# A change to a kernel

A Trainium2 kernel in raw Bass. Each change is traced through the code before it is run; then its result is given, and at the end why.

## The inputs

From the reference program:

~~~python
kernel_name = 'mk_decoder_postln_d2_seqx_r4_7d8794'
~~~

The reference program's inputs, by name, type and shape:

~~~text
x: float32 [32, 100, 256]
ctx_1024: float32 [32, 361, 256]
mask_Bx1xSxS2_ik1: int32 [32, 1, 100, 361]
L0_attn_Wq: float32 [256, 1024]
L0_attn_bq: float32 [1024]
L0_attn_Wk: float32 [256, 1024]
L0_attn_bk: float32 [1024]
L0_attn_Wv: float32 [256, 1024]
L0_attn_bv: float32 [1024]
L0_attn_Wo: float32 [1024, 256]
L0_attn_bo: float32 [256]
L0_xattn_Wq: float32 [256, 256]
L0_xattn_Wk: float32 [256, 256]
L0_xattn_Wv: float32 [256, 256]
L0_xattn_Wo: float32 [256, 256]
L0_xattn_bo: float32 [256]
L0_ffn_weight: float32 [256, 256]
L0_ffn_bias: float32 [256]
L1_attn_Wk: float32 [256, 256]
L1_attn_Wq: float32 [256, 256]
L1_attn_Wv: float32 [256, 256]
L1_attn_Wu: float32 [256, 256]
L1_attn_kln_w: float32 [16]
L1_attn_kln_b: float32 [16]
L1_attn_qln_w: float32 [16]
L1_attn_qln_b: float32 [16]
L1_xattn_Wq: float32 [256, 256]
L1_xattn_bq: float32 [256]
L1_xattn_Wk: float32 [256, 256]
L1_xattn_bk: float32 [256]
L1_xattn_Wv: float32 [256, 256]
L1_xattn_bv: float32 [256]
L1_xattn_Wo: float32 [256, 256]
L1_xattn_bo: float32 [256]
L1_ffn_gate_w: float32 [256, 32]
L1_ffn_shared_gate_w: float32 [256, 512]
L1_ffn_shared_up_w: float32 [256, 512]
L1_ffn_shared_down_w: float32 [512, 256]
L1_ffn_routed_gate_w: float32 [32, 256, 512]
L1_ffn_routed_up_w: float32 [32, 256, 512]
L1_ffn_routed_down_w: float32 [32, 512, 256]
~~~

## The kernel

This version passes the check below. Parts that the changes do not touch are left out, as marked.

~~~python
from contextlib import ExitStack
import numpy as np
import concourse.bass as bass
from concourse import mybir
F32 = mybir.dt.float32
BF16 = mybir.dt.bfloat16
I32 = mybir.dt.int32
ALU = mybir.AluOpType
ACT = mybir.ActivationFunctionType
AX = mybir.AxisListType
P = 128
B = 32
S = 100
# ... lines 14 to 16 left out
KEYS = [(0, 128), (128, 128), (256, 105)]
# ... lines 18 to 27 left out
        self.sem, self.per, self.unit = place.sem(name), per, unit
        self.credit, self.start = credit, credit * unit + one
    def at(self, i, n):
        assert -self.credit <= n <= self.per, (n, self.credit, self.per)
        return self.sem, i * (self.per * self.unit) + (n * self.unit + self.start)
# ... lines 33 to 39 left out
        self.eng, self.turns, self.sem, self.i, self.per, self.n = eng, turns, sem, i, per, 0
# ... lines 41 to 83 left out
def tanh_attention(nc, x, xT, Wq, bq, Wk, bk, Wv, bv, Wo, bo, out):
    H, HD = 16, 64
    U = 4
# ... lines 87 to 89 left out
    with ExitStack() as ctx:
# ... lines 91 to 108 left out
        pT = a.sb("pT", [S, 2, H, S])
# ... lines 110 to 122 left out
        tr = a.psum("tr")
# ... lines 124 to 131 left out
        v_done = Event(a, "v_done", 2 * U, 3)
# ... lines 133 to 138 left out
        tr_done = Event(a, "tr_done", 2 * U, 2)
# ... lines 140 to 188 left out
        def _(pool):
# ... lines 190 to 195 left out
            with pool.Fori(0, G) as g:
                chain = Chain(pool, turns, pool_step, g, U * NORM_STEPS)
                def causal(u):
                    for r in range(4):
                        stand(pool, turns, *exp_done.at(g, 4 * u + r + 1))
                        heads = pT[:, u % 2, 4 * r:4 * r + 4, :]
# ... lines 202 to 218 left out
        def _(pe):
            open_all(pe, proj_done, sc_done, pv_done, tr_done, yo_done)
            pe.wait_ge(w_in, 16 * LOADS)
            pe.wait_ge(setup, 5)
            def group(m, side):
# ... lines 224 to 256 left out
                def values(u):
                    pe.wait_ge(*v_done.at(g, 2 * u + 2))
                    for r in range(4):
                        pe.wait_ge(*p_done.at(g, 4 * u + r + 1))
                        pe.wait_ge(*o_done.at(g, 4 * u + r - 1))
                        for j in range(4):
                            h = 4 * r + j
                            mm = pe.matmul(pv[r % 2][0:S, j * VW:(j + 1) * VW], pT[:, u % 2, h, :], v[:, u % 2, h, :],
                                           start=True, stop=True)
                        mm.then_inc(pv_done.sem, 1)
                def turn(u):
                    for t in range(2):
                        pe.wait_ge(*o_done.at(g, 4 * u + 2 * t + 2))
                        pe.wait_ge(*oT_done.at(g, 2 * u + t))
                        for j in range(4):
                            c = 4 * t + j
                            mm = pe.transpose(tr[:, j * S:(j + 1) * S], o[:, u % 2, c * P:(c + 1) * P], ident[0:S, 0:S])
                        mm.then_inc(tr_done.sem, 1)
# ... lines 275 to 283 left out
                for u in range(U):
# ... lines 285 to 287 left out
                    if u >= 1:
                        turn(u - 1)
# ... lines 290 to 292 left out
                turn(U - 1)
# ... lines 294 to 298 left out
        def _(act):
            open_all(act, qk_done, v_done, exp_done, oT_done, y_done)
            act.wait_ge(w_in, 16 * LOADS)
            act.wait_ge(setup, 5)
            with act.Fori(0, G) as g:
# ... lines 304 to 314 left out
                def tanh_v(u):
                    act.wait_ge(*pv_done.at(g, 4 * u - 4))
                    for hf in range(2):
                        act.wait_ge(*vpre_done.at(g, 2 * u + hf + 1))
                        act.activation(v[:, u % 2, 8 * hf:8 * hf + 8, 0:HD],
                                       vpre[:, u % 2, 512 * hf:512 * hf + 512].rearrange("p (h d) -> p h d", d=HD),
                                       ACT.Tanh).then_inc(v_done.sem, 1)
                def exps(u):
                    for r in range(4):
                        act.wait_ge(*sc_done.at(g, 4 * u + r + 1))
                        act.activation(pT[:, u % 2, 4 * r:4 * r + 4, :].rearrange("p h s -> p (h s)"),
                                       sc[r % 2][0:S, 0:4 * S], ACT.Exp, scale=HD ** -0.5).then_inc(exp_done.sem, 1)
                def copy_turned(u):
                    act.wait_ge(*yo_done.at(g, u - 1))
                    for t in range(2):
                        act.wait_ge(*tr_done.at(g, 2 * u + t + 1))
                        act.activation(oT[:, u % 2, 4 * t:4 * t + 4, :].rearrange("p c s -> p (c s)"),
                                       tr[:, 0:4 * S], ACT.Copy).then_inc(oT_done.sem, 1)
# ... lines 333 to 338 left out
                for u in range(U):
# ... lines 340 to 342 left out
                    if u >= 1:
                        copy_turned(u - 1)
                        tanh_y(u - 1)
                copy_turned(U - 1)
                tanh_y(U - 1)
        @block.vector
        def _(dve):
            open_all(dve, vpre_done, rec_done, o_done, ypre_done, z_done, st_done, mv_done)
            dve.wait_ge(w_in, 16 * LOADS)
            with dve.Fori(0, G) as g:
                def bias_v(u):
                    for hf in range(2):
                        dve.wait_ge(*v_done.at(g, 2 * u + hf - 3))
# ... lines 356 to 358 left out
                def normalise(u):
                    dve.wait_ge(*tr_done.at(g, 2 * u - 2))
# ... lines 361 to 387 left out
def cross_attention(nc, x, cT, mask, parity, WqT, WkT, WvT, WoT, bo, out):
    H, HD = 16, 16
    NK = len(KEYS)
    with ExitStack() as ctx:
# ... lines 392 to 408 left out
        vm = a.sb("vm", [P, 2, NK, H, 2 * HD])
# ... lines 410 to 414 left out
        pT = a.sb("pT", [P, 2, NK, 4 * S])
# ... lines 416 to 424 left out
        tr = [a.psum(f"tr{n}") for n in range(2)]
# ... lines 426 to 439 left out
        v_done = Event(a, "v_done", 3)
# ... lines 441 to 446 left out
        tr_done = Event(a, "tr_done", 4 * NK, 3 * NK)
        ca_done = Event(a, "ca_done", 2 * NK)
        cd_done = Event(a, "cd_done", 2 * NK)
# ... lines 450 to 464 left out
        def lag(m, u, r, steps):
            return (m, u, r - steps) if r >= steps else (*prev(m, u), r - steps + 4)
# ... lines 467 to 564 left out
        def _(pe):
            open_all(pe, proj_done, sc_done, tr_done, ov_done, yo_done)
            pe.wait_ge(w_in, 16 * LOADS)
            pe.wait_ge(setup, 4)
            def turn_x(m, u):
                n = 2 * m + u
                pe.wait_ge(*xq_in[u].at(m, 1))
                pe.wait_ge(*z_done.at(n, -2))
                pe.wait_ge(*v_done.at(n, 0))
                for k in range(KD):
                    mm = pe.transpose(proj[:, k * S:(k + 1) * S], xq[:, u, k * P:(k + 1) * P], ident[0:S, 0:S])
                mm.then_inc(proj_done.sem, 1)
            def project_q(m, u):
                n = 2 * m + u
                pe.wait_ge(*xT_done.at(n, 1))
                for c in range(KD):
                    for k in range(KD):
                        mm = pe.matmul(proj[:, c * S:(c + 1) * S], wq[:, k, c * P:(c + 1) * P], xT[:, k * S:(k + 1) * S],
                                       start=(k == 0), stop=(k == KD - 1))
                mm.then_inc(proj_done.sem, 1)
            def project_k(m, u, c):
                n = 2 * m + u
                if c == 0:
                    pe.wait_ge(*cT_in[u].at(m, 1))
                    pe.wait_ge(*qm_done.at(n, 1))
                else:
                    pe.wait_ge(*kT_done.at(n, 1))
                for k in range(KD):
                    mm = pe.matmul(proj[:, 0:S2], wk[:, k, c * P:(c + 1) * P], cTs[:, u, k, :],
                                   start=(k == 0), stop=(k == KD - 1))
                mm.then_inc(proj_done.sem, 1)
            def project_v(m, u, t):
                n = 2 * m + u
                k0, kn = KEYS[t]
                if t == 0:
                    pe.wait_ge(*kT_done.at(n, 2))
                else:
                    pe.wait_ge(*v_done.at(n, t))
                for k in range(KD):
                    mm = pe.matmul(proj[0:kn, 0:D], cTs[:, u, k, k0:k0 + kn], wv[:, k, :],
                                   start=(k == 0), stop=(k == KD - 1))
                mm.then_inc(proj_done.sem, 1)
            def scores(m, u, r):
                n = 2 * m + u
                if r == 0:
                    pe.wait_ge(*qm_done.at(n, 1))
                    pe.wait_ge(*kT_done.at(n, 2))
                pe.wait_ge(*mx_done.at(n, 4 * r))
                for j in range(4):
                    rows = slice(32 * j, 32 * j + 32)
                    c, e = r // 2, r % 2
                    pe.matmul(sc[j][0:S, 0:S2], qm[rows, u, e, c * S:(c + 1) * S], kT[rows, u, c, :],
                              start=True, stop=True).then_inc(sc_done.sem, 1)
            def turn(m, u, r, t):
                n = 2 * m + u
                f = NK * r + t
                if t == 0:
                    pe.wait_ge(*pn_done.at(n, r + 1))
                pe.wait_ge(*(cd_done if f % 2 else ca_done).at(n, f // 2))
                k0, kn = KEYS[t]
                for j in range(4):
                    mm = pe.transpose(tr[f % 2][0:kn, j * S:(j + 1) * S], p[:, r, j, k0:k0 + kn], ident[0:S, 0:S])
                mm.then_inc(tr_done.sem, 1)
            def values(m, u, r):
                n = 2 * m + u
                c, e = r // 2, r % 2
                if r == 0:
                    pe.wait_ge(*v_done.at(n, 3))
                    pe.wait_ge(*oT_done.at(n, 0))
                for done in (ca_done, cd_done):
                    last = max(f for f in range(NK * r, NK * r + NK) if (f % 2 == 1) == (done is cd_done))
                    pe.wait_ge(*done.at(n, last // 2 + 1))
                for t, (k0, kn) in enumerate(KEYS):
                    for j in range(4):
                        h = 8 * c + 2 * j + e
                        mm = pe.matmul(ov[32 * j:32 * j + 32, c * S:(c + 1) * S],
                                       vm[0:kn, u, t, h, :], pT[0:kn, r % 2, t, j * S:(j + 1) * S],
                                       start=(t == 0 and e == 0), stop=(t == NK - 1 and e == 1))
                mm.then_inc(ov_done.sem, 1)
            def project_out(m, u, ahead):
                n = 2 * m + u
                pe.wait_ge(*oT_done.at(n, 1))
                pe.wait_ge(*z_done.at(n, 0))
                if ahead:
                    pe.wait_ge(*v_done.at(n + 1, 3))
                for k in range(KD):
                    mm = pe.matmul(proj[0:S, 0:D], oT[:, u, k * S:(k + 1) * S], wo[:, k, :], start=(k == 0), stop=(k == KD - 1))
                mm.then_inc(yo_done.sem, 1)
            def sequence(m, u, behind=True, here=True, ahead=True):
                following = (m, 1) if u == 0 else (m + 1, 0)
                for r in range(4):
                    if here:
# ... lines 657 to 677 stand in the diff
            project_k(0, 0, 1)
            for t in range(NK):
                project_v(0, 0, t)
            passes(pe, sequence)
        @block.scalar
        def _(act):
            open_all(act, xT_done, kT_done, exp_done, ca_done, oT_done)
            act.wait_ge(setup, 4)
            def copy_x(m, u):
                n = 2 * m + u
                act.wait_ge(*proj_done.at(n, 1))
                act.activation(xT[:, :], proj[:, 0:KD * S], ACT.Copy).then_inc(xT_done.sem, 1)
            def copy_k(m, u, c):
                n = 2 * m + u
                act.wait_ge(*proj_done.at(n, 3 + c))
                act.activation(kT[:, u, c, :], proj[:, 0:S2], ACT.Copy).then_inc(kT_done.sem, 1)
            def exps(m, u, r, j):
                n = 2 * m + u
                if j == 0:
                    act.wait_ge(*tr_done.at(n, NK * (r - 3)))
# ... lines 698 to 711 stand in the diff
                act.wait_ge(*yo_done.at(n, -1))
                act.activation(oT[:, u, :], ov[:, 0:KD * S], ACT.Copy).then_inc(oT_done.sem, 1)
# ... lines 714 to 735 stand in the diff
            passes(act, sequence)
        @block.vector
        def _(dve):
            open_all(dve, qm_done, v_done, mb_done, mx_done, cd_done, rec_done, z_done, st_done, mv_done)
            dve.wait_ge(w_in, 16 * LOADS)
            dve.wait_ge(setup, 4)
            def part_heads(m, u):
                n = 2 * m + u
                dve.wait_ge(*proj_done.at(n, 2))
                for e in range(2):
                    ins = dve.tensor_scalar(qm[:, u, e, :], proj[:, 0:KD * S], par[:, e:e + 1], None, ALU.mult)
                ins.then_inc(qm_done.sem, 1)
            def copy_v(m, u, t):
                n = 2 * m + u
                kn = KEYS[t][1]
                dve.wait_ge(*proj_done.at(n, 5 + t))
                dve.wait_ge(*ov_done.at(n, -4))
                bank = proj[0:kn, 0:D].rearrange("p (g e d) -> p g e d", e=2, d=HD)
                for e in range(2):
                    ins = dve.tensor_copy(vm[0:kn, u, t, e:H:2, HD * e:HD * e + HD], bank[:, :, e, :])
                ins.then_inc(v_done.sem, 1)
            def mask_bias(m, u):
                n = 2 * m + u
                dve.wait_ge(*ms_in[u].at(m, 1))
                dve.tensor_scalar(mb[:, u, :], ms[:, u, :], 0.0, -1e10, ALU.is_equal, ALU.mult).then_inc(mb_done.sem, 1)
            def maximum(m, u, r, j):
                n = 2 * m + u
                if r == 0 and j == 0:
                    dve.wait_ge(*mb_done.at(n, 1))
                if j == 0:
                    dve.wait_ge(*exp_done.at(n, 4 * r - 4))
# ... lines 767 to 780 stand in the diff
                dve.reciprocal(rec[:, r, :], den[:, r, :]).then_inc(rec_done.sem, 1)
            def output(m, u):
                n = 2 * m + u
                dve.wait_ge(*yo_done.at(n, 1))
                dve.wait_ge(*xb_done.at(n, 1))
                dve.wait_ge(*xn_done.at(n, -1))
                dve.tensor_tensor(z[:, u, :], proj[0:S, 0:D], xb[:, u, :], ALU.add).then_inc(z_done.sem, 1)
                dve.wait_ge(*z_done.at(n, 1))
                dve.bn_stats(stats[:, u, :], z[:, u, :]).then_inc(st_done.sem, 1)
                stand(dve, turns, *st_done.at(n, 1))
                dve.bn_aggr(mv[:, u, :], stats[:, u, :]).then_inc(mv_done.sem, 1)
# ... lines 792 to 817 stand in the diff
            mask_bias(0, 0)
            passes(dve, sequence)
def quantised_linear(nc, x, W, bias, out):
    BLOCK = 32
    T = 5
    GROUPS = TILES // T
    PAIRS = GROUPS // 2
    W_COLS, X_COLS = KD * D, T * D
    NB = X_COLS // BLOCK
    ONE = 1.5 * 2.0 ** 20
    PER = 1.5 * 2.0 ** 23
    STEPS = 13
    with ExitStack() as ctx:
        a = Place(nc, ctx, "ql")
        ws = a.sb("ws", [P, W_COLS])
        wd = a.sb("wd", [P, W_COLS])
        wT = a.sb("wT", [P, KD, D])
        bs = a.sb("bs", [P, D])
        ident = a.sb("ident", [P, P])
        half = a.sb("half", [P, T])
        xs = a.sb("xs", [P, 2, X_COLS])
        xd = a.sb("xd", [P, 2, X_COLS])
        amax = a.sb("amax", [P, NB])
        scale = a.sb("scale", [P, 2, NB])
        inv = a.sb("inv", [P, NB])
        t_ = a.sb("t", [P, X_COLS])
        tie = a.sb("tie", [P, X_COLS])
        big = a.sb("big", [P, X_COLS])
        near = a.sb("near", [P, 2, X_COLS])
        xT = a.sb("xT", [P, 2, D])
        xb = a.sb("xb", [P, 2, X_COLS])
        z = a.sb("z", [P, 2, T, D])
        stats = a.sb("stats", [P, 2, T, 6])
        mv = a.sb("mv", [P, 2, T, 2])
        rstd = a.sb("rstd", [P, 2, T])
        nbias = a.sb("nbias", [P, 2, T])
        xn = a.sb("xn", [P, 2, T, D])
        tr = [a.psum(f"tr{n}") for n in range(2)]
        yo = [a.psum(f"yo{n}") for n in range(T)]
        turns = a.sem("turns")
        w_in = a.sem("w_in")
        setup = a.sem("setup")
        wn_done = a.sem("wn_done")
        wq_done = a.sem("wq_done")
        wtr_done = a.sem("wtr_done")
        wT_done = a.sem("wT_done")
        w_step = a.sem("w_step")
        x_step = a.sem("x_step")
        pool_step = a.sem("pool_step")
        x_in = [Event(a, f"x_in{n}", 1, unit=16) for n in range(2)]
        stored = [Event(a, f"stored{n}", 1, unit=16) for n in range(2)]
        near_done = Event(a, "near_done", 1, 2)
        xd_done = Event(a, "xd_done", 1, 2)
        tr_done = Event(a, "tr_done", T, T)
        xT_done = Event(a, "xT_done", T, 2)
        yo_done = Event(a, "yo_done", T, 2)
        xb_done = Event(a, "xb_done", 1, 2)
        z_done = Event(a, "z_done", T, T)
        st_done = Event(a, "st_done", 1)
        mv_done = Event(a, "mv_done", 1)
        xn_done = Event(a, "xn_done", T, T)
        x_g = x.rearrange("(g p t) d -> g p (t d)", p=P, t=T)
        out_g = out.rearrange("(g p t) d -> g p (t d)", p=P, t=T)
        def cut(ap, t):
            return ap[:, t * D:(t + 1) * D]
        def passes(eng, body):
            with eng.Fori(0, PAIRS) as m:
                body(m, 0)
                body(m, 1)
            body(PAIRS, 0)
        block = ctx.enter_context(nc.Block())
        @block.sync
        def _(sp):
            open_all(sp, *x_in, *stored)
            sp.dma_start(ws[:, :].rearrange("p (o k) -> p o k", k=D), W.rearrange("(o p) k -> p o k", p=P)).then_inc(w_in, 16)
            sp.dma_start(bs[:, :], bias).then_inc(w_in, 16)
            def load(m, u):
                n = 2 * m + u
                sp.wait_ge(*xb_done.at(n, -1))
                stand(sp, turns, *near_done.at(n, -1))
# ... lines 898 to 914 left out
        def _(pool):
# ... lines 916 to 927 left out
            def times_scale(m, u):
                n = 2 * m + u
                pool.wait_ge(*near_done.at(n, 1))
                pool.wait_ge(*tr_done.at(n, -T))
# ... lines 932 to 960 left out
        def _(pe):
            open_all(pe, tr_done, yo_done)
# ... lines 963 to 969 left out
            def turn(m, u, t):
                n = 2 * m + u
                if t == 0:
                    pe.wait_ge(*xd_done.at(n, 1))
                pe.wait_ge(*xT_done.at(n, t - 1))
                for k in range(KD):
                    mm = pe.transpose(tr[t % 2][:, k * P:(k + 1) * P], xd[:, u, t * D + k * P:t * D + (k + 1) * P], ident[:, :])
                mm.then_inc(tr_done.sem, 1)
# ... lines 978 to 985 left out
            def group(m, u):
                for t in range(T + 1):
                    if t < T:
                        turn(m, u, t)
# ... lines 990 to 993 left out
        def _(act):
            open_all(act, xT_done)
            for o in range(KD):
                act.wait_ge(wtr_done, o + 1)
                for k in range(KD):
                    ins = act.activation(wT[:, k, o * P:(o + 1) * P], yo[o][:, k * P:(k + 1) * P], ACT.Copy)
                ins.then_inc(wT_done, 1)
            def group(m, u):
                n = 2 * m + u
                for t in range(T):
                    act.wait_ge(*tr_done.at(n, t + 1))
                    act.wait_ge(*yo_done.at(n, t - 1))
                    act.activation(xT[:, t % 2, :], tr[t % 2][:, 0:D], ACT.Copy).then_inc(xT_done.sem, 1)
# ... lines 1007 to 1067 left out
def normed_attention(nc, x, heads01, causal, WkqT, WvT, WuT, ln_w, ln_b, out):
    H, HD = 16, 16
    HC = P // HD
    HH = 2 * H
    with ExitStack() as ctx:
# ... lines 1073 to 1100 left out
        pT = a.sb("pT", [S, 2, 4 * S])
# ... lines 1102 to 1110 left out
        tr = [a.psum(f"tr{n}") for n in range(2)]
# ... lines 1112 to 1129 left out
        v_done = Event(a, "v_done", 1)
# ... lines 1131 to 1137 left out
        tr_done = Event(a, "tr_done", 4, 1)
        ca_done = Event(a, "ca_done", 2)
        cd_done = Event(a, "cd_done", 2)
# ... lines 1141 to 1252 left out
        def _(pe):
            open_all(pe, proj_done, sc_done, tr_done, ov_done, yo_done)
            pe.wait_ge(w_in, 16 * LOADS)
            pe.wait_ge(setup, 4)
            def turn_x(m, u):
                n = 2 * m + u
                pe.wait_ge(*xq_in[u].at(m, 1))
                pe.wait_ge(*v_done.at(n, 0))
# ... lines 1261 to 1285 left out
            def turn(m, u, r):
                n = 2 * m + u
                pe.wait_ge(*pn_done.at(n, r + 1))
                pe.wait_ge(*(cd_done if r % 2 else ca_done).at(n, r // 2))
                for j in range(4):
                    mm = pe.transpose(tr[r % 2][0:S, j * S:(j + 1) * S], p[:, r % 2, j, :], ident[0:S, 0:S])
                mm.then_inc(tr_done.sem, 1)
            def values(m, u, r):
                n = 2 * m + u
                if r == 0:
                    pe.wait_ge(*v_done.at(n, 1))
                    pe.wait_ge(*oT_done.at(n, 0))
                pe.wait_ge(*(cd_done if r % 2 else ca_done).at(n, r // 2 + 1))
                for j in range(4):
                    h = 4 * r + j
                    g = h // 2
                    mm = pe.matmul(ov[32 * (g % 4):32 * (g % 4) + 32, (g // 4) * S:(g // 4 + 1) * S],
                                   vm[:, u, h, :], pT[:, r % 2, j * S:(j + 1) * S], start=(j % 2 == 0), stop=(j % 2 == 1))
# ... lines 1304 to 1311 left out
            def sequence(m, u, behind=True, here=True, ahead=True, beyond=True):
                following = (m, 1) if u == 0 else (m + 1, 0)
                for r in range(4 if here else 2):
                    if here:
                        scores(m, u, r)
                    if r >= 1:
                        if here:
                            turn(m, u, r - 1)
                    elif behind:
                        turn(*prev(m, u), 3)
# ... lines 1322 to 1340 left out
        def _(act):
            open_all(act, xT_done, v_done, sq_done, qk_done, exp_done, ca_done, oT_done)
            act.wait_ge(setup, 4)
            def copy_x(m, u):
                n = 2 * m + u
                act.wait_ge(*proj_done.at(n, 1))
                act.activation(xT[:, :], proj[0][:, 0:KD * S], ACT.Copy).then_inc(xT_done.sem, 1)
            def copy_v(m, u):
                n = 2 * m + u
                act.wait_ge(*proj_done.at(n, 3))
                act.wait_ge(*ov_done.at(n, -4))
                bank = proj[0][0:S, 0:D].rearrange("p (g e d) -> p g e d", e=2, d=HD)
                for e in range(2):
                    ins = act.activation(vm[:, u, e:H:2, HD * e:HD * e + HD], bank[:, :, e, :], ACT.Copy)
                ins.then_inc(v_done.sem, 1)
# ... lines 1356 to 1359 left out
            def copy_kq(m, u):
# ... lines 1361 to 1363 left out
                act.activation(kT[:, :, :].rearrange("p k s -> p (k s)"), proj[1][:, 0:KD * S], ACT.Copy)
                act.activation(qT[:, u, :, :].rearrange("p k s -> p (k s)"), proj[1][:, KD * S:2 * KD * S],
                               ACT.Copy).then_inc(qk_done.sem, 1)
            def exps(m, u, r):
                n = 2 * m + u
                act.wait_ge(*tr_done.at(n, r - 1))
# ... lines 1370 to 1373 left out
            def copy_turned(m, u, r):
                n = 2 * m + u
                if r % 2 == 0:
                    act.wait_ge(*ov_done.at(n, r - 1))
                    act.wait_ge(*tr_done.at(n, r + 1))
                    act.activation(pT[:, 0, :], tr[0][0:S, 0:4 * S], ACT.Copy).then_inc(ca_done.sem, 1)
            def copy_out(m, u):
# ... lines 1381 to 1383 left out
                act.activation(oT[:, u, :], ov[:, 0:KD * S], ACT.Copy).then_inc(oT_done.sem, 1)
            def sequence(m, u, behind=True, here=True, ahead=True, beyond=True):
                following = (m, 1) if u == 0 else (m + 1, 0)
                for r in range(4 if here else 2):
# ... lines 1388 to 1391 left out
                    if r >= 1:
                        if here:
                            copy_turned(m, u, r - 1)
                    elif behind:
                        copy_turned(*prev(m, u), 3)
                    if ahead:
                        if r == 1:
                            copy_v(*following)
# ... lines 1400 to 1406 left out
            copy_v(0, 0)
# ... lines 1408 to 1413 left out
        def _(dve):
            open_all(dve, sum_done, mean_done, c_done, sum2_done, cn_done, mx_done, cd_done, rec_done, pn_done, z_done,
# ... lines 1416 to 1443 left out
            def copy_turned(m, u, r):
                n = 2 * m + u
                if r % 2:
                    dve.wait_ge(*ov_done.at(n, r - 1))
                    dve.wait_ge(*tr_done.at(n, r + 1))
                    dve.tensor_copy(pT[:, 1, :], tr[1][0:S, 0:4 * S]).then_inc(cd_done.sem, 1)
# ... lines 1450 to 1466 left out
            def sequence(m, u, behind=True, here=True, ahead=True, beyond=True):
                following = (m, 1) if u == 0 else (m + 1, 0)
                for r in range(4 if here else 2):
                    if here:
                        maxima(m, u, r)
                    if r >= 1:
                        if here:
                            copy_turned(m, u, r - 1)
                    elif behind:
                        copy_turned(*prev(m, u), 3)
# ... lines 1477 to 1492 left out
def sparse_attention(nc, x, cT, heads4, Wq, bq, Wk, bk, Wv, bv, Wo, bo, out, sum_max, newton, tag):
    H, HD = 16, 16
    HC = P // HD
    NK = len(KEYS)
# ... lines 1497 to 1502 left out
    with ExitStack() as ctx:
# ... lines 1504 to 1522 left out
        vm = a.sb("vm", [P, 2, NK, H, 2 * HD])
# ... lines 1524 to 1540 left out
        pT = a.sb("pT", [P, 2, NK, 4 * S])
# ... lines 1542 to 1551 left out
        tr = [a.psum(f"tr{n}") for n in range(2)]
# ... lines 1553 to 1563 left out
        v_done = Event(a, "v_done", 3, 1)
# ... lines 1565 to 1574 left out
        tr_done = Event(a, "tr_done", 4 * NK, 8 * NK)
        ca_done = Event(a, "ca_done", 2 * NK)
        cd_done = Event(a, "cd_done", 2 * NK)
# ... lines 1578 to 1690 left out
        def _(pe):
            open_all(pe, proj_done, sc_done, tr_done, ov_done, yo_done)
            pe.wait_ge(w_in, 16 * LOADS)
            pe.wait_ge(setup, 4)
            def bank_free(n, f):
                if f < 2:
                    pe.wait_ge(*v_done.at(n, f - 1))
                elif f < 7:
                    pe.wait_ge(*qk_done.at(n, f - 1))
                else:
                    pe.wait_ge(*v_done.at(n, 1))
# ... lines 1702 to 1726 left out
            def project_v(m, u):
                n = 2 * m + u
                for t, (k0, kn) in enumerate(KEYS):
                    bank_free(n, 5 + t)
                    for k in range(KD):
                        mm = pe.matmul(proj[(5 + t) % 2][0:kn, 0:D], cTs[:, u, k, k0:k0 + kn], wv[:, k, :],
# ... lines 1733 to 1742 left out
            def turn(m, u, r, t):
                n = 2 * m + u
                f = NK * r + t
                if t == 0:
                    pe.wait_ge(*p_done.at(n, r // 2 + 1))
                pe.wait_ge(*(cd_done if f % 2 else ca_done).at(n, f // 2))
                k0, kn = KEYS[t]
                for j in range(4):
                    mm = pe.transpose(tr[f % 2][0:kn, j * S:(j + 1) * S], zs[:, u, 4 * r + j, k0:k0 + kn], ident[0:S, 0:S])
                mm.then_inc(tr_done.sem, 1)
            def values(m, u, r, t):
                n = 2 * m + u
                f = NK * r + t
                if r == 0 and t == 0:
                    pe.wait_ge(*v_done.at(n, 3))
                    pe.wait_ge(*oT_done.at(n, 0))
                pe.wait_ge(*(cd_done if f % 2 else ca_done).at(n, f // 2 + 1))
                kn = KEYS[t][1]
                for j in range(4):
                    h = 4 * r + j
                    g = h // 2
                    mm = pe.matmul(ov[32 * (g % 4):32 * (g % 4) + 32, (g // 4) * S:(g // 4 + 1) * S],
                                   vm[0:kn, u, t, h, :], pT[0:kn, r % 2, t, j * S:(j + 1) * S],
                                   start=(t == 0 and j % 2 == 0), stop=(t == NK - 1 and j % 2 == 1))
                if t == NK - 1:
# ... lines 1768 to 1775 left out
            def sequence(m, u, behind=True, here=True, ahead=True):
                following = (m, 1) if u == 0 else (m + 1, 0)
                for r in range(5):
                    if ahead and r < 3:
                        (turn_x, project_q, project_k)[r](*following)
                    for t in range(NK):
                        if ahead and r >= 2:
                            scores(*following, 4 * (r - 2) + t)
                        if behind and r < 4:
                            turn(*prev(m, u), r, t)
# ... lines 1786 to 1805 left out
        def _(act):
            open_all(act, qk_done, z_in, total_done, p_done, ca_done, oT_done)
            act.wait_ge(w_in, 16 * LOADS)
            act.wait_ge(setup, 4)
            def copy_proj(m, u, f):
# ... lines 1811 to 1813 left out
                if f == 0:
                    ins = act.activation(xT[:, :], bank[:, 0:KD * S], ACT.Copy)
# ... lines 1816 to 1822 left out
            def copy_scores(m, u, h):
                n = 2 * m + u
                if h % 4 == 0:
                    act.wait_ge(*tr_done.at(n, NK * (h // 4 + 1) - 8 * NK))
# ... lines 1827 to 1829 left out
            def sums(m, u, s, here, copy, turned):
# ... lines 1831 to 1841 left out
                for j in range(HALF):
# ... lines 1843 to 1850 left out
                    if j in TURNED and turned and s < 4:
                        copy_turned(*turned, s, TURNED.index(j))
# ... lines 1853 to 1861 left out
            def copy_turned(m, u, r, t):
                n = 2 * m + u
                kn = KEYS[t][1]
                f = NK * r + t
                if f % 2 == 0:
                    act.wait_ge(*ov_done.at(n, r - 1))
                    act.wait_ge(*tr_done.at(n, f + 1))
                    act.activation(pT[0:kn, r % 2, t, :], tr[0][0:kn, 0:4 * S], ACT.Copy).then_inc(ca_done.sem, 1)
            def copy_out(m, u):
# ... lines 1871 to 1873 left out
                act.activation(oT[:, u, :], ov[:, 0:KD * S], ACT.Copy).then_inc(oT_done.sem, 1)
# ... lines 1875 to 1894 left out
        def _(dve):
            open_all(dve, v_done, cand_done, high_done, start_done, t_done, count_done, worst_done, cd_done, z_done,
# ... lines 1897 to 1901 left out
            def copy_v(m, u):
                n = 2 * m + u
                dve.wait_ge(*ov_done.at(n, -4))
                for t, (k0, kn) in enumerate(KEYS):
                    dve.wait_ge(*proj_done.at(n, 6 + t))
                    split = lambda ap: ap.rearrange("p (g e d) -> p g e d", e=2, d=HD)
                    for e in range(2):
                        ins = dve.tensor_tensor(vm[0:kn, u, t, e:H:2, HD * e:HD * e + HD],
                                                split(proj[(5 + t) % 2][0:kn, 0:D])[:, :, e, :],
                                                split(bvs[0:kn, :])[:, :, e, :], ALU.add)
                    ins.then_inc(v_done.sem, 1)
            def candidates(m, u, h):
                n = 2 * m + u
                stand(dve, turns, *sc_done.at(n, h + 1))
                for q, (k0, kn) in enumerate(PARTS):
                    ins = dve.max(cand[:, h, 8 * q:8 * q + 8], sc[h % SC][0:S, k0:k0 + kn])
# ... lines 1918 to 1951 left out
            def counts(m, u, s, chain, here, find, start, turned):
# ... lines 1953 to 1961 left out
                for j in range(HALF):
# ... lines 1963 to 1974 left out
                    if j in TURNED and turned and s < 4:
                        copy_turned(*turned, s, TURNED.index(j))
# ... lines 1977 to 1994 left out
            def copy_turned(m, u, r, t):
                n = 2 * m + u
                kn = KEYS[t][1]
                f = NK * r + t
                if f % 2:
                    dve.wait_ge(*ov_done.at(n, r - 1))
                    dve.wait_ge(*tr_done.at(n, f + 1))
                    dve.tensor_copy(pT[0:kn, r % 2, t, :], tr[1][0:kn, 0:4 * S]).then_inc(cd_done.sem, 1)
# ... lines 2003 to 2014 left out
            def sequence(m, u, behind=True, here=True, ahead=True):
# ... lines 2016 to 2028 left out
                if ahead:
                    copy_v(*following)
# ... lines 2031 to 2035 left out
            copy_v(0, 0)
# ... lines 2037 to 2072 left out
def route_rows(nc, x, gate, shared, consts, rows_in, rows_out, acc, slot_i, owner_i, far):
# ... lines 2074 to 2077 left out
    with ExitStack() as ctx:
# ... lines 2079 to 2083 left out
        before = cs[:, E:E + P]
# ... lines 2085 to 2200 left out
        def _(pe):
# ... lines 2202 to 2228 left out
            for c, (t0, t1) in enumerate(((0, CUT), (CUT, TILES))):
# ... lines 2230 to 2275 left out
        def _(act):
            open_all(act, xT_done, scaled_done, sg_done, hT_done, eT_done)
            act.wait_ge(setup, 4)
            def copy_x(m, u):
                n = 2 * m + u
                for t in range(T):
                    act.wait_ge(*xtr_done.at(n, t + 1))
                    act.wait_ge(*lgp_done.at(n, t - 1))
                    act.activation(xlT[:, t % 2, :], trx[:, 0:D], ACT.Copy).then_inc(xT_done.sem, 1)
# ... lines 2285 to 2294 left out
            def scale_rows(m, u):
# ... lines 2296 to 2298 left out
                act.activation(scaled[:, u, :], xs[:, bass.ds(n, 1), :].rearrange("p t d -> p (t d)"), ACT.Copy,
# ... lines 2300 to 2304 left out
            def copy_h(n, u):
                act.wait_ge(*htr_done.at(n, 1))
                act.wait_ge(*y_done.at(n, -1))
                act.activation(hT[:, u, :], trh[:, :], ACT.Copy).then_inc(hT_done.sem, 1)
            def copy_e(n, u):
                act.wait_ge(*etr_done.at(n, 1))
                act.wait_ge(*up_done.at(n, -1))
                act.activation(xeT[:, u, :], trx[:, 0:D], ACT.Copy).then_inc(eT_done.sem, 1)
# ... lines 2313 to 2329 left out
        def _(dve):
# ... lines 2331 to 2376 left out
            for c, (t0, t1) in enumerate(((0, CUT), (CUT, TILES))):
# ... lines 2378 to 2400 left out
def expert_tiles(nc, tag, experts, rows_in, rows_out, owner_i, first, count):
    PAIRS = count // 2
    with ExitStack() as ctx:
# ... lines 2404 to 2497 left out
        def _(act):
            open_all(act, eT_done, sg_done, hT_done, *stored_y)
            def gate(m, u):
# ... lines 2501 to 2503 left out
                act.activation(xeT[:, u, :], trx[:, 0:D], ACT.Copy).then_inc(eT_done.sem, 1)
# ... lines 2505 to 2507 left out
            def copy_h(m, u):
# ... lines 2509 to 2511 left out
                act.activation(hT[:, u, :], trh[:, :], ACT.Copy).then_inc(hT_done.sem, 1)
# ... lines 2513 to 2754 left out
~~~

## The check

Each version is built for the chip and then run in the instruction-level simulator with its race detector on. The run must end, and the outputs must be finite and agree with the reference within bounds. A version can fail by a data race, a semaphore race, a deadlock, NaN or inf, wrong values, a read of memory that it has not written, or a refusal by the build. The simulator fills memory that was never written with NaN and refuses most reads of bytes that still belong to an earlier tile. The race detector takes semaphore waits and drains, with what follows from them, as order. Queue order serves between TensorE's matmuls and transposes, except in the row-tile case below; on another engine it does not order a compute instruction's write after an earlier compute instruction's read, whatever the distance. It also counts as data races, when nothing orders them, two engines on one PSUM bank and 32-partition quadrant, reads included; two matmuls from different row tiles of one tiling mode into one bank and quadrant; and two Pool instructions in which different Q7 cores both read or both write the same 16 partitions, the cores being counted from each operand's start partition. A wait on an engine's compute instruction covers its earlier compute instructions. Most reads of SBUF or PSUM bytes last written under another tensor's name are refused, padding included.

## Change 1, to the kernel above

~~~diff
--- before.py
+++ after.py
@@ -657,21 +657,22 @@
                         scores(m, u, r)
                     turning = (r >= 2 and here) or (r < 2 and behind)
                     weighing = (r == 3 and here) or (r < 3 and behind)
+                    if turning:
+                        turn(*lag(m, u, r, 2), 0)
                     if weighing:
                         values(*lag(m, u, r, 3))
-                    if turning:
-                        turn(*lag(m, u, r, 2), 0)
                     if ahead:
                         (lambda: turn_x(*following), lambda: project_k(*following, 0),
                          lambda: project_v(*following, 0), lambda: project_v(*following, 2))[r]()
                     if turning:
                         turn(*lag(m, u, r, 2), 1)
-                        turn(*lag(m, u, r, 2), 2)
                     if ahead and r < 3:
                         (lambda: project_q(*following), lambda: project_k(*following, 1),
                          lambda: project_v(*following, 1))[r]()
                     if behind and r == 3:
                         project_out(*prev(m, u), ahead)
+                    if turning:
+                        turn(*lag(m, u, r, 2), 2)
             turn_x(0, 0)
             project_q(0, 0)
             project_k(0, 0, 0)
@@ -698,14 +699,13 @@
                 act.wait_ge(*mx_done.at(n, 4 * r + j + 1))
                 act.activation(p[:, r, j, :], sm[:, r % 2, j, :], ACT.Exp, bias=nb[:, r % 2, j:j + 1], scale=-1.0,
                                accum_out=den[:, r, j:j + 1]).then_inc(exp_done.sem, 1)
-            def copy_turned(m, u, r):
-                n = 2 * m + u
+            def copy_turned(m, u, r, t):
+                n = 2 * m + u
+                f = NK * r + t
+                kn = KEYS[t][1]
                 act.wait_ge(*ov_done.at(n, r - 1))
-                for t, (k0, kn) in enumerate(KEYS):
-                    f = NK * r + t
-                    if f % 2 == 0:
-                        act.wait_ge(*tr_done.at(n, f + 1))
-                        act.activation(pT[0:kn, r % 2, t, :], tr[0][0:kn, 0:4 * S], ACT.Copy).then_inc(ca_done.sem, 1)
+                act.wait_ge(*tr_done.at(n, f + 1))
+                act.activation(pT[0:kn, r % 2, t, :], tr[0][0:kn, 0:4 * S], ACT.Copy).then_inc(ca_done.sem, 1)
             def copy_out(m, u):
                 n = 2 * m + u
                 act.wait_ge(*ov_done.at(n, 4))
@@ -714,22 +714,29 @@
             def sequence(m, u, behind=True, here=True, ahead=True):
                 following = (m, 1) if u == 0 else (m + 1, 0)
                 for r in range(4):
+                    turned = (r >= 2 and here) or (r < 2 and behind)
                     if here:
                         exps(m, u, r, 0)
+                    if turned and r % 2 == 0:
+                        copy_turned(*lag(m, u, r, 2), 0)
+                    if here:
                         exps(m, u, r, 1)
                     if ahead and r == 0:
                         copy_x(*following)
-                    if ahead and r == 1:
-                        copy_k(*following, 0)
-                    if (r >= 2 and here) or (r < 2 and behind):
-                        copy_turned(*lag(m, u, r, 2))
                     if behind and r == 2:
                         copy_out(*prev(m, u))
                     if here:
                         exps(m, u, r, 2)
+                    if ahead and r == 1:
+                        copy_k(*following, 0)
+                    if turned and r % 2 == 1:
+                        copy_turned(*lag(m, u, r, 2), 1)
+                    if here:
                         exps(m, u, r, 3)
                     if ahead and r == 1:
                         copy_k(*following, 1)
+                    if turned and r % 2 == 0:
+                        copy_turned(*lag(m, u, r, 2), 2)
             copy_x(0, 0)
             copy_k(0, 0, 0)
             copy_k(0, 0, 1)
@@ -767,14 +774,13 @@
                 stand(dve, turns, *sc_done.at(n, 4 * r + j + 1))
                 dve.tensor_tensor_reduce(sm[:, r % 2, j, :], sc[j][0:S, 0:S2], mb[:, u, :], -1 / 4, 3e38,
                                          ALU.add, ALU.min, nb[:, r % 2, j:j + 1]).then_inc(mx_done.sem, 1)
-            def copy_turned(m, u, r):
-                n = 2 * m + u
+            def copy_turned(m, u, r, t):
+                n = 2 * m + u
+                f = NK * r + t
+                kn = KEYS[t][1]
                 dve.wait_ge(*ov_done.at(n, r - 1))
-                for t, (k0, kn) in enumerate(KEYS):
-                    f = NK * r + t
-                    if f % 2:
-                        dve.wait_ge(*tr_done.at(n, f + 1))
-                        dve.tensor_copy(pT[0:kn, r % 2, t, :], tr[1][0:kn, 0:4 * S]).then_inc(cd_done.sem, 1)
+                dve.wait_ge(*tr_done.at(n, f + 1))
+                dve.tensor_copy(pT[0:kn, r % 2, t, :], tr[1][0:kn, 0:4 * S]).then_inc(cd_done.sem, 1)
             def reciprocals(m, u, r):
                 n = 2 * m + u
                 dve.wait_ge(*exp_done.at(n, 4 * r + 4))
@@ -792,26 +798,34 @@
             def sequence(m, u, behind=True, here=True, ahead=True):
                 following = (m, 1) if u == 0 else (m + 1, 0)
                 for r in range(4):
+                    turned = (r >= 2 and here) or (r < 2 and behind)
                     if here:
                         maximum(m, u, r, 0)
                         maximum(m, u, r, 1)
                     if (r >= 1 and here) or (r < 1 and behind):
                         reciprocals(*lag(m, u, r, 1))
-                    if ahead and r == 3:
-                        copy_v(*following, 1)
+                    if turned and r % 2 == 1:
+                        copy_turned(*lag(m, u, r, 2), 0)
                     if here:
                         maximum(m, u, r, 2)
+                    if ahead and r == 3:
+                        copy_v(*following, 2)
+                    if here:
                         maximum(m, u, r, 3)
-                    if ahead and r >= 2:
-                        copy_v(*following, 2 * r - 4)
-                    if (r >= 2 and here) or (r < 2 and behind):
-                        copy_turned(*lag(m, u, r, 2))
+                    if ahead and r == 2:
+                        copy_v(*following, 0)
+                    if turned and r % 2 == 0:
+                        copy_turned(*lag(m, u, r, 2), 1)
                     if ahead and r == 0:
                         part_heads(*following)
                     if ahead and r == 1:
                         mask_bias(*following)
+                    if ahead and r == 2:
+                        copy_v(*following, 1)
                     if behind and r == 3:
                         output(*prev(m, u))
+                    if turned and r % 2 == 1:
+                        copy_turned(*lag(m, u, r, 2), 2)
             part_heads(0, 0)
             for t in range(NK):
                 copy_v(0, 0, t)
~~~

### Trace

1. The diff, hunk by hunk, all in `cross_attention`.
 - PE `sequence`: `turn(...,0)` moves ahead of `values`. `turn(...,2)` moves to the end of the trip, behind `project_q`/`project_k`/`project_v(…,1)` and `project_out`. Touches `tr[0..1]`, `proj`, `ov`, `ca_done`, `cd_done`.
 - ACT `copy_turned`: one `t` per call, the parity test dropped from the body. Touches `pT`, `tr[0]`, `ca_done`.
 - ACT `sequence`: even r copies t=0 after `exps` 0 and t=2 at the end; odd r copies t=1 after `exps` 2. `copy_k(…,0)` moves behind `exps` 2.
 - DVE `copy_turned`: same split. Touches `pT`, `tr[1]`, `cd_done`.
 - DVE `sequence`: odd r copies t=0 early and t=2 last; even r copies t=1. `copy_v` 0 and 1 now run at r=2, and `copy_v` 2 at r=3 between `maximum` 2 and 3. Touches `vm`, `proj`, `v_done`.

2. Does each engine copy the right f? NK=3, f = 3r'+t, and `lag(…,2)` keeps the parity of r. For r' even, f is even at t=0,2 (ACT, `tr[0]`) and odd at t=1 (DVE, `tr[1]`). For r' odd, t=0,2 are DVE and t=1 is ACT. The calls match, and each engine counts in rising f, so `ca_done` and `cd_done` keep their values.

3. Is `pT[:, r % 2]` still free when copied? Both copies keep `wait_ge(*ov_done.at(n, r - 1))`, so `values(r'-2)` has ended. That was issued one trip earlier on PE.

4. Does the PE swap lock up? Call the current sequence index c.
 - Trip 0: `turn` f=6 of c-1 needs `ca_done` 3, that is f=4, which ACT copied in trip 3 of c-1. `values(c-1,1)` needs f=3,4,5; f=5 is DVE's last act in that trip, and its turn precedes on PE. `turn_x` follows; `turn` f=7 needs f=5; `project_q` needs `copy_x`, which sits behind ACT's copy of f=6, whose turn is already issued. `turn` f=8 needs f=6.
 - Trip 1: `turn` f=9; `values(c-1,2)`; `project_k` 0, which needs `qm_done` from trip 0; `turn` f=10, which needs f=8. ACT runs `copy_k` 0 and then copies f=10; `project_k` 1 waits only for `copy_k` 0. `turn` f=11 needs f=9, copied early in DVE's trip.
 - Trip 2: `turn` f=0 of c; `values(c-1,3)` with f=11 done; `project_v` 0; `turn` f=1; `project_v` 1 needs `copy_v` 0, which DVE runs before its copy of f=1; `turn` f=2 needs f=0. ACT's `copy_out` waits for `values(c-1,3)`, issued before `project_v` 0.
 - Trip 3: `turn` f=3 needs f=1; `values(c,0)` needs f=0,1,2; `project_v` 2 needs `copy_v` 1, in DVE trip 2; `turn` f=4 needs f=2; `project_out`; `turn` f=5 needs f=3.
 No cycle shows in these trips. The first sequence (no `behind`) and the last (no `here`) only drop members from them.

5. Is `vm[:, u]` free for the moved `copy_v`? `wait_ge(*ov_done.at(n, -4))` with n=c+1 asks for all four `values` of c-1. The fourth is issued in trip 2 before `project_v` 0, so the bytes are free and the wait can be met.

6. Who protects the single `proj` bank between its users? Its order of writers is `turn_x`, `project_q`, `project_k` 0/1, `project_v` 0/1/2 for c+1, then `project_out` for c-1. `project_v` t≥1 waits `v_done.at(n, t)`, so copies 0 and 1 have finished reading before they are overwritten. The remaining pair is `copy_v(c+1, 2)`, reading `proj[0:105, 0:D]`, and `project_out(c-1)`, writing `proj[0:S, 0:D]`.

7. Which waits stand before `project_out`? It is called as `project_out(*prev(m, u), ahead)`, so inside it n = c-1. It waits for:
 - `oT_done.at(n, 1)`: ACT's `copy_out(c-1)`, trip 2.
 - `z_done.at(n, 0)`: the output of c-2.
 - `v_done.at(n + 1, 3)`: the third copy of index c, since n+1 = c. `v_done` has per=3, so this is 3c+3 plus the start, while the third copy of c+1 brings 3c+6. With c=1 the wait asks for 6 copies, and the copy at stake is the ninth.
 Those copies of c were made one sequence earlier, so this line does not hold `project_out` behind `copy_v(c+1, 2)`. The body of `prev` is left out, but its pairing with `following`, and `values` of r=3 running at trip 2, fix it as c-1.

8. What ordered the pair in the old text? There `turn(…,2)` of r'=1 (f=5) stood before `project_out` and waited `cd_done.at(c, 2)`, the copy of f=3. The old DVE ran `copy_v(*following, 2)` and then `copy_turned`, so that copy of f=3 came behind `copy_v` 2, and the wait covered it. The order was carried by that neighbour.

9. Does anything replace it? Now f=5's turn stands after `project_out`, and DVE copies f=3 before `copy_v` 2, so both halves of the cover are gone. PE waits between `project_v(c+1, 2)` and `project_out` are `turn` f=4's `ca_done.at(c, 2)` (ACT's f=2, end of trip 2) and the three in step 7. `turn` f=3 waits on `cd_done` 1, earlier still. `scores(c,3)` waits on `mx_done` 12, the maxima of r=2. None is produced by or after `copy_v(c+1, 2)`, which itself waits for `proj_done.at(c+1, 7)` from that same `project_v` 2.

10. Is it a conflict the check counts? PE writes and DVE reads the same bank, the same partitions 0..99 and the same columns, on two engines. The Trainium skill's PSUM page says such an overlap on one bank and quadrant is an error that the hardware does not arbitrate. The detector takes only waits and drains as order across engines, and there is none. The pair exists in each sequence with both `behind` and `ahead`, the first being c=1.

11. Remaining place: `output(c-1)` reads `proj` after `yo_done`, and the next `turn_x` waits `z_done.at(n, -2)`, which with n=c+2 is the output of c-1. This closes.

12. Weighing: no lock-up, bad shape or unwritten read was found, and the new operands are the old ones. The unordered `project_out` against `copy_v(following, 2)` holds on any schedule, so the race detector should report it at the first steady sequence, before any final comparison. The forecast is a data race on the `proj` bank.

Verdict before the run: it fails with a data race (chance of passing: 4 in 100).

### Result

The version failed with a data race.

~~~text
PsumBankConflict: PSUM bank conflict (core 0): DVE READ(ca_proj) and the earlier PE WRITE(ca_proj) both use PSUM bank 7, partitions 0-31, and nothing orders them: the earlier instruction is PE instruction #1874 and engine DVE is only synchronized with PE instructions through #1868.
Prior Instruction I-2545 :  PE Matmult out=[dt.float32@ca_proj_set:[[512, 100], [1, 256]]] in=[dt.float32@ca_wo_set+256:[[512, 128], [1, 256]], dt.float32@ca_oT_set+100:[[400, 128], [1, 100]]] start_tensor_calc=False stop_tensor_calc=True tile_size=(128, 128) tile_position=(0, 0)  update:S[ca_yo_done]++1
Current Instruction I-4231 : DVE TensorCopy wait:S[ca_ov_done]>=9 out=[dt.float32@ca_vm_set+1024:[[3072, 105], [64, 8], [1, 16]]] in=[dt.float32@ca_proj_set:[[512, 105], [32, 8], [1, 16]]] 
~~~

## Trying a fix

Steps 7 and 9 found this: PE #1874 is `project_out(0)`, and the DVE read into `vm` at +1024 is `copy_v` of t=2, index 2, on `ca_proj`, bank 7. The wait must name `n + 2`, since `project_out` gets c-1 and the copy is of c+1.

~~~diff
--- before.py
+++ after.py
@@ -647,5 +647,5 @@
                 pe.wait_ge(*z_done.at(n, 0))
                 if ahead:
-                    pe.wait_ge(*v_done.at(n + 1, 3))
+                    pe.wait_ge(*v_done.at(n + 2, 3))
                 for k in range(KD):
                     mm = pe.matmul(proj[0:S, 0:D], oT[:, u, k * S:(k + 1) * S], wo[:, k, :], start=(k == 0), stop=(k == KD - 1))
~~~

The wait now covers all three copies of c+1, so `project_out` follows the last read of `proj`. DVE reaches that copy after `maximum` 2 and the copy of f=3; their producers on PE stand earlier, so no cycle appears. The count equals the one `turn_x` of c+2 already uses. Without `ahead`, `values` of r=0 has waited for the copies of c. The remaining risk is a later fault in the moved copies or in left-out Pool lines. Chance of passing: 90 in 100.

The patched version passed the check.

The pass confirms that `v_done.at(n + 2, 3)` closes the conflict in the simulator and that no second fault shows there; the patched version was not run on a chip. It cures the fault with the order that the bank needs and keeps the whole change. It gives up the racing overlap of `project_out` with `copy_v` 2. The try's indices 0 and 2 likely hold, but rest on left-out `ov_done` arguments.

## Why change 1 failed

By the check's wording, two engines on one bank and quadrant need a wait between them. Before the change, the wait of `turn` f=5 carried that order, not `project_out`'s own `v_done` wait.

A chip run could also go wrong (not run): `project_out` can overwrite values of V not yet copied, or collide with the read, which the PSUM page says the hardware does not arbitrate.

The trace in hindsight. The forecast was right. Step 7 decided it, with 6 copies asked for against the ninth at stake; steps 8 and 9 found the lost cover. Step 7 rested on `prev`, whose body is left out, as it said; the message supports its reading, since both `oT` and `vm` are used at u=0, which fits indices two apart. The patched version's pass bears out step 4, that nothing locks up, and step 5, that `vm` is free, as far as the simulator goes, since both reorderings stand in it unchanged.

To carry over. When an instruction that carries a wait, or one that such a wait counts, is moved past a user of a shared buffer or PSUM bank, list which neighbour's wait had ordered the last read before the next write, and recount the index in the writer's own wait: here `n + 1` named the sequence before the one whose copy reads the bank last.
